# A change to a kernel

A Trainium2 kernel in raw Bass. Each change is traced through the code before it is run; then its result is given, and at the end why.

## The inputs

From the reference program:

~~~python
kernel_name = 'mk_vit_tower_cls_d1_tok_img256_r4_d1f86f'
~~~

The reference program's inputs, by name, type and shape:

~~~text
x: float32 [64, 64, 64, 1]
cls_tok: float32 [1, 1, 64]
L0_tok_p_w: float32 [3, 32]
L0_tok_p_b: float32 [32]
L0_tok_fw1: float32 [4, 32, 32, 12, 12, 2]
L0_tok_fw2: float32 [4, 32, 32, 12, 12, 2]
L0_tok_w_w: float32 [4, 32, 32]
L0_tok_w_b: float32 [4, 32]
L0_tok_bn_g: float32 [4, 32]
L0_tok_bn_b: float32 [4, 32]
L0_tok_q_w: float32 [32, 1]
L0_tok_q_b: float32 [1]
L0_attn_kln_weight: float32 [8, 1, 8]
L0_attn_kln_bias: float32 [8, 1, 8]
L0_attn_vln_weight: float32 [8, 1, 8]
L0_attn_vln_bias: float32 [8, 1, 8]
L0_ffn_router_w: float32 [8, 64]
L0_ffn_w1: float32 [8, 64, 64]
L0_ffn_b1: float32 [8, 64]
L0_ffn_w2: float32 [8, 64, 64]
L0_ffn_b2: float32 [8, 64]
~~~

## The kernel

This version passes the check below. Parts that the changes do not touch are left out, as marked.

~~~python
import numpy as np
import concourse.bass as bass
from concourse import mybir
from contextlib import ExitStack
BATCH, SIDE, CHANNELS, LAYERS = 64, 64, 32, 4
KX_HALF, KY = 12, 12
KX = 2 * KX_HALF
POSITIONS = SIDE * SIDE
QUAD = 4
QUADS = BATCH // QUAD
PAIRS = QUADS // 2
FEATURE_ROWS = 3
BN_EPS = 1e-5
HEADS, HEAD_DIM = 8, 8
DIM = HEADS * HEAD_DIM
EXPERTS = 8
TOKENS = SIDE + 1
LN_EPS = 1e-5
SLOTS = BATCH // 2 + 1
# ... lines 20 to 25 left out
    for half in range(2):
# ... lines 27 to 66 left out
def tower_kernel(nc, images, p_rows, p_cols, mode_w, conv_w, layer_cols, q_cols, cls_tok, head_rows,
# ... lines 68 to 74 left out
    half_d = nc.dram_tensor("half_inverse", [KY * 2, 4, 16, BATCH * CHANNELS], fp32, kind="Internal").ap()
    tok_d = nc.dram_tensor("token_maps", [BATCH, 8, 512], fp32, kind="Internal").ap()
    ctx = ExitStack()
    with ctx:
        def sem(name):
            return ctx.enter_context(nc.semaphore(name))
        def sems(name, n=2):
            return [sem(f"{name}{i}") for i in range(n)]
# ... lines 83 to 94 left out
        ps = ctx.enter_context(nc.psum_tensor("ps", [128, 8, 512], fp32))
        top = [0]
# ... lines 97 to 99 left out
        def view(at, n):
            if at + n <= 2 * POSITIONS:
                return inputs[:, at:at + n]
            if at + n <= AT_ARENA:
                return modes_region[:, at - 2 * POSITIONS:at - 2 * POSITIONS + n]
            return arena[:, at - AT_ARENA:at - AT_ARENA + n]
        at_in = take(2 * POSITIONS)
        at_modes = take(MODES)
        at_map = take(2 * POSITIONS)
# ... lines 109 to 111 left out
        at_img = take(POSITIONS)
        at_half = take(2 * 2048)
        vin = [view(at_in + s * POSITIONS, POSITIONS) for s in range(2)]
        vmap = [view(at_map + s * POSITIONS, POSITIONS) for s in range(2)]
# ... lines 116 to 155 left out
        estage = [view(take(128), 128) for _ in range(2)]
        mv = view(take(2), 2)
        tiny = view(take(8), 8)
        sc, sh = view(take(1), 1), view(take(1), 1)
# ... lines 160 to 166 stand in the diff
        layer_in = sem("layer_in")
        t_ready = sem("t_ready")
        t_prod = sem("t_prod")
        e_copied = sems("e_copied")
        f_in = sems("f_in")
        f_high, f_low = sem("f_high"), sem("f_low")
        t_split = sem("t_split")
        r_copied = sems("r_copied")
        g_high, g_low = sem("g_high"), sem("g_low")
        ld = [sems("ld_a"), sems("ld_b")]
        relu_done = sem("relu_done")
        transposed = sem("transposed")
        dft_full = sem("dft_full")
        part_a, part_v = sem("part_a"), sem("part_v")
        xs_full = sem("xs_full")
        modes_a, modes_v = sem("modes_a"), sem("modes_v")
        w_in = sems("w_in", 4)
        signed = sem("signed")
        mix_full = sems("mix_full")
        mix_ev = sems("mix_ev")
        mix_st = sems("mix_st")
        kx_in = sems("kx_in")
        ix_full = sems("ix_full")
        ix_ev = sems("ix_ev")
        ix_st = sems("ix_st")
        g_in = sems("g_in")
        out_full = sems("out_full")
        out_ev = sems("out_ev")
        stat_done = sems("stat_done")
        map_st = sems("map_st")
        bn_v, bn_p, bn_s = sem("bn_v"), sem("bn_p"), sem("bn_s")
        bn_ready = sem("bn_ready")
        vchain = sem("vchain")
        proj_full, proj_ev, proj_st = sems("proj_full"), sems("proj_ev"), sems("proj_st")
        passed = sem("passed")
        from_one = [dft_full, xs_full, modes_a, modes_v, *out_ev, *stat_done, *map_st, *proj_ev, *proj_st]
        def past(n):
            return n + 1
        at_tail = at_small - 4 * SLOTS - 3 * SLOTS * HEADS
        COLS = SLOTS * DIM
        MAPS = (BATCH // 2) * DIM
        TCOLS = SLOTS * 128
        tok = lambda n=COLS: view(take(n), n)
        as_slots = lambda t: t.rearrange("p (s d) -> p s d", d=DIM)
        as_heads = lambda t: t.rearrange("p (g d) -> p g d", d=HEAD_DIM)
        bf16 = mybir.dt.bfloat16
        top[0] = at_modes
        h0, n1, dev, sq, kk, vk, hsum = (tok() for _ in range(7))
        hrows = view(take(256), 256)
        router = view(take(EXPERTS), EXPERTS)
        w1 = view(take(512), 512)
        w2 = view(take(256), 256).rearrange("p (e d) -> p e d", d=DIM)
        b1 = view(take(4), 4)
        b2 = view(take(DIM), DIM)
        picks = view(take(512), 512)
# ... lines 222 to 228 stand in the diff
        assert top[0] <= at_tail
        h1, n2 = kk, vk
        outt = view(at_modes + 4 * COLS, 2048 + 128)
        top[0] = 0
# ... lines 233 to 235 left out
        n2r = take_r(TCOLS)
        w1h, w1l, rth, rtl = take_r(512), take_r(512), take_r(EXPERTS), take_r(EXPERTS)
        kvm = hid[1][:, 0:4096]
        kvc = view(take(DIM), DIM)
        clst = view(take(DIM), DIM)
        assert top[0] <= at_modes
        comb3 = h0[:, 1320:2112].rearrange("p (s e) -> p s e", e=24)
        s1, s2, s3, s4 = (view(at_tail + SLOTS * i, SLOTS) for i in range(4))
        g1, g2, g3 = (view(at_tail + 4 * SLOTS + SLOTS * HEADS * i, SLOTS * HEADS) for i in range(3))
        tok_in = sem("tok_in")
        ln_sum, ln_root = sem("ln_sum"), sem("ln_root")
        n1_ready, kv_ready = sem("n1_ready"), sem("kv_ready")
# ... lines 248 to 268 stand in the diff
        def wait_full(eng, k):
            eng.wait_ge(job_full[k % 2], k // 2 + 1)
        def wait_evacuated(eng, k):
            eng.wait_ge(job_ev[k % 2], k // 2 + 1)
        def sync_constants(sp):
            sp.dma_start(as_slots(h0)[:, BATCH // 2, :], cls_tok.broadcast_to([128, DIM])).then_inc(tok_in, 16)
            sp.dma_start(hrows.rearrange("p (a d) -> p a d", a=4),
                         head_rows.unsqueeze(0).broadcast_to([128, 4, DIM])).then_inc(tok_in, 16)
            for i in range(2):
                rows = slice(64 * i, 64 * i + 64)
                sp.dma_start(router[rows], router_t).then_inc(tok_in, 16)
                sp.dma_start(w1[rows].rearrange("p (e f) -> p e f", e=EXPERTS), w1_t).then_inc(tok_in, 16)
            sp.dma_start(w2, w2_rows).then_inc(tok_in, 16)
            sp.dma_start(b1, b1_cols).then_inc(tok_in, 16)
# ... lines 283 to 294 stand in the diff
                sp.wait_ge(out_ready, i + 1)
                for e in range(2):
                    sp.dma_start(out[32 * i + e:32 * i + 32:2, 1:TOKENS, :].rearrange("s t d -> t s d"),
                                 o[64 * e:64 * e + 64, 16 * i:16 * i + 16, :]).then_inc(stored, 16)
            sp.wait_ge(out_ready, 3)
            sp.dma_start(out[:, 0, :], o[0:BATCH, BATCH // 2, :]).then_inc(stored, 16)
# ... lines 301 to 309 stand in the diff
                    .then_inc(ln_root, 1)
            else:
                nc.scalar.activation(g3[:, hd], g2[:, hd], ACT.Sqrt, bias=0.0, scale=1.0 / (HEAD_DIM - 1))\
                    .then_inc(ln_root, 1)
        def scalar_tokens(act):
            def evac(k, dst, rows, width):
                wait_full(act, k)
# ... lines 317 to 330 stand in the diff
            nc.scalar.activation(g2, g1, ACT.Exp).then_inc(exp_out, 1)
            def gelu(p):
                for i, (at, n) in enumerate(PARTS):
                    k = up_job(p, i)
                    wait_full(act, k)
                    src = ps[:, bank(k):bank(k) + 4, :].rearrange("p b n -> p (b n)")[:, 0:n]
                    nc.scalar.activation(hid[p][:, at:at + n], src, ACT.Gelu, bias=b1[:, p:p + 1])\
                        .then_inc(job_ev[k % 2], 1)
            for p in range(EXPERTS // 2 - 1):
                gelu(p)
            for i, (at, n) in enumerate(PARTS):
                evac(J_CT + i, combt[0:24, at:at + n], 24, n).then_inc(job_ev[(J_CT + i) % 2], 1)
            gelu(EXPERTS // 2 - 1)
            evac(J_OUT, outt[:, 0:2048], 128, 2048).then_inc(job_ev[J_OUT % 2], 1)
            evac(J_OUT + 1, outt[0:64, 2048:2176], 64, 128).then_inc(job_ev[(J_OUT + 1) % 2], 1)
        def tensor_tokens(pe):
            def begin(k):
                pe.wait_ge(job_ev[k % 2], k // 2)
            def cols(k, rows, width):
                return ps[rows, bank(k):bank(k) + 4, :].rearrange("p b n -> p (b n)")[:, 0:width]
            def turn(k, tiles, source, rows):
                begin(k)
                for i, t in enumerate(tiles):
                    last = nc.tensor.transpose(cols(k, rows, 2048)[:, 128 * i:128 * i + 128], source[:, t, :],
                                               ident)
                last.then_inc(job_full[k % 2], 1)
            groups = (range(0, 16), range(16, 32), range(32, 33))
            low, high = slice(0, 64), slice(64, 128)
# ... lines 359 to 368 stand in the diff
                             stop=True).then_inc(job_full[J_KVC % 2], 1)
            for e, k in ((0, J_KV), (1, J_KV2)):
                begin(k)
                rows = slice(64 * e, 64 * e + 64)
                for t in range(BATCH // 2):
                    last = nc.tensor.matmul(cols(k, low, 2048)[:, 64 * t:64 * t + 64], k3[rows, t, :],
                                            v3[rows, t, :], start=True, stop=True)
                last.then_inc(job_full[k % 2], 1)
            wait_evacuated(pe, J_KV)
            wait_evacuated(pe, J_KV2)
            for k, tiles in ((J_ATT, groups[0]), (J_ATT2, groups[1])):
                begin(k)
                for i, t in enumerate(tiles):
# ... lines 382 to 386 left out
                last.then_inc(job_full[k % 2], 1)
            begin(J_CLS)
            for b in range(BATCH):
# ... lines 390 to 392 left out
            last.then_inc(job_full[J_CLS % 2], 1)
            wait_evacuated(pe, J_CLS)
            begin(J_CLST)
# ... lines 396 to 402 stand in the diff
                        last = nc.tensor.matmul(cols(k, rows, 2048)[:, 128 * j:128 * j + 128], as_slots(n2)[:, t, :],
                                                ident, start=True, stop=True)
                last.then_inc(job_full[k % 2], 1)
# ... lines 406 to 408 left out
            begin(J_LOG)
            for t in range(SLOTS):
                for i, part in enumerate((rth, rtl)):
                    last = nc.tensor.matmul(cols(J_LOG, slice(0, 128), 264)[:, 8 * t:8 * t + 8],
                                            n2r[:, 128 * t:128 * t + 128], part, start=(i == 0), stop=(i == 1))
            last.then_inc(job_full[J_LOG % 2], 1)
            def up(p):
                for i, (at, n) in enumerate(PARTS):
                    k = up_job(p, i)
                    begin(k)
                    for j, part in enumerate((w1h, w1l)):
                        for c in range(0, n, 512):
                            w = min(512, n - c)
                            last = nc.tensor.matmul(ps[:, bank(k) + c // 512, 0:w], part[:, 128 * p:128 * p + 128],
                                                    n2r[:, at + c:at + c + w], start=(j == 0), stop=(j == 1))
                    last.then_inc(job_full[k % 2], 1)
            for p in range(EXPERTS // 2 - 1):
                up(p)
            pe.wait_ge(split_ready, 1)
            for i, tiles in enumerate(groups):
                turn(J_CT + i, tiles, comb3, slice(0, 24))
# ... lines 430 to 457 stand in the diff
                                           outt[:, 128 * c:128 * c + 128], ident)
            last.then_inc(job_full[(J_OUT + 2) % 2], 1)
            begin(J_OUT + 3)
            nc.tensor.transpose(cols(J_OUT + 3, slice(0, 128), 64), outt[0:64, 2048:2176], ident[0:64, 0:64])\
                .then_inc(job_full[(J_OUT + 3) % 2], 1)
        def vector_first_norms(dve, link, a, n, k):
            sl, hd = spans(a, n)
            at = slice(DIM * a, DIM * (a + n))
            x3, d3, q3 = (as_slots(t)[:, sl, :] for t in (h0, dev, sq))
            wide = lambda t: t[:, sl].unsqueeze(2).broadcast_to([128, n, DIM])
            link(nc.vector.reduce_sum(s1[:, sl], x3, AX.X))
            link(nc.vector.tensor_scalar(s4[:, sl], s1[:, sl], 1.0 / DIM, None, ALU.mult))
            link(nc.vector.tensor_tensor(d3, x3, wide(s4), ALU.subtract))
            link(nc.vector.tensor_tensor(sq[:, at], dev[:, at], dev[:, at], ALU.mult))
            nc.vector.reduce_sum(s2[:, sl], q3, AX.X).then_inc(ln_sum, 1)
            dve.wait_ge(ln_root, k)
            link(nc.vector.reciprocal(s4[:, sl], s3[:, sl]))
            link(nc.vector.tensor_tensor(as_slots(n1)[:, sl, :], d3, wide(s4), ALU.mult))
            nc.vector.tensor_tensor(hsum[:, at], h0[:, at], n1[:, at], ALU.add).then_inc(n1_ready, 1)
            n3, d3, q3 = (as_heads(t)[:, hd, :] for t in (n1, dev, sq))
            wide = lambda t: t[:, hd].unsqueeze(2).broadcast_to([128, n * HEADS, HEAD_DIM])
            link(nc.vector.reduce_sum(g1[:, hd], n3, AX.X))
            link(nc.vector.tensor_scalar(g2[:, hd], g1[:, hd], 1.0 / HEAD_DIM, None, ALU.mult))
            link(nc.vector.tensor_tensor(d3, n3, wide(g2), ALU.subtract))
            link(nc.vector.tensor_tensor(sq[:, at], dev[:, at], dev[:, at], ALU.mult))
            nc.vector.reduce_sum(g2[:, hd], q3, AX.X).then_inc(ln_sum, 1)
            dve.wait_ge(ln_root, k + 1)
            link(nc.vector.tensor_scalar(g1[:, hd], g3[:, hd], LN_EPS, None, ALU.add))
            link(nc.vector.reciprocal(g2[:, hd], g1[:, hd]))
            link(nc.vector.tensor_tensor(q3, d3, wide(g2), ALU.mult))
            row = lambda i: hrows[:, 64 * i:64 * i + 64].unsqueeze(1).broadcast_to([128, n, DIM])
            k3, v3, q3 = (as_slots(t)[:, sl, :] for t in (kk, vk, sq))
            link(nc.vector.tensor_tensor(k3, q3, row(0), ALU.mult))
            nc.vector.tensor_tensor(v3, q3, row(2), ALU.mult)
            link(nc.vector.tensor_tensor(k3, k3, row(1), ALU.add))
            last = nc.vector.tensor_tensor(v3, v3, row(3), ALU.add)
            if a == BATCH // 2:
                link(last)
                last = nc.vector.tensor_scalar(vk[:, MAPS:COLS], vk[:, MAPS:COLS], 1.0 / 64, None, ALU.mult)
            last.then_inc(kv_ready, 1)
        def vector_chain(dve, links):
            def link(ins):
                links[0] += 1
# ... lines 501 to 510 stand in the diff
            for whole, high, low in ((w1, w1h, w1l), (router, rth, rtl)):
                nc.vector.tensor_copy(high, whole).then_inc(parted, 1)
                dve.wait_ge(parted, 1 if whole is w1 else 3)
                nc.vector.tensor_tensor(low, whole, high.bitcast(fp32), ALU.subtract).then_inc(parted, 1)
            heads = lambda n: head_mask[0:64].unsqueeze(1).broadcast_to([64, n, DIM])
            wait_full(dve, J_KVC)
            link(nc.vector.tensor_tensor(kvc[0:64], ps[0:64, bank(J_KVC), 0:64], head_mask[0:64], ALU.mult))
            dve.sem_inc(job_ev[J_KVC % 2], 1)
            for k, at in ((J_KV, 0), (J_KV2, 2048)):
                wait_full(dve, k)
                src = ps[0:64, bank(k):bank(k) + 4, :].rearrange("p b (i d) -> p (b i) d", d=DIM)
                dst = kvm[0:64, at:at + 2048].rearrange("p (i d) -> p i d", d=DIM)
                link(nc.vector.tensor_tensor(dst, src, heads(32), ALU.mult))
                nc.vector.tensor_tensor(dst, dst, kvc[0:64].unsqueeze(1).broadcast_to([64, 32, DIM]), ALU.add)\
                    .then_inc(job_ev[k % 2], 1)
            def last_norm(i, a, n):
                x3, d3, q3 = (as_slots(t)[:, a:a + n, :] for t in (h1, dev, sq))
                at = slice(DIM * a, DIM * (a + n))
                wide = lambda t: t[:, a:a + n].unsqueeze(2).broadcast_to([128, n, DIM])
                link(nc.vector.reduce_sum(s1[:, a:a + n], x3, AX.X))
                link(nc.vector.tensor_scalar(s4[:, a:a + n], s1[:, a:a + n], 1.0 / DIM, None, ALU.mult))
# ... lines 532 to 538 stand in the diff
                wait_full(dve, k)
                nc.vector.tensor_tensor(h1[:, at:at + 1024], ps[:, bank(k):bank(k) + 2, :]
                                        .rearrange("p b n -> p (b n)"), hsum[:, at:at + 1024], ALU.add)\
                    .then_inc(job_ev[k % 2], 1)
                wait_evacuated(dve, k)
# ... lines 544 to 555 stand in the diff
                nc.vector.tensor_tensor(n2r[64:128, at:at + n], src, n2r[64:128, at:at + n].bitcast(fp32),
                                        ALU.subtract).then_inc(job_ev[k % 2], 1)
            wait_full(dve, J_LOG)
            e3 = lambda t: t.rearrange("p (s e) -> p s e", e=EXPERTS)
            wide = lambda t: t.unsqueeze(2).broadcast_to([128, SLOTS, EXPERTS])
            fall = falling.unsqueeze(1).broadcast_to([128, SLOTS, EXPERTS])
            logits = ps[:, bank(J_LOG), 0:SLOTS * EXPERTS]
            link(nc.vector.reduce_max(s1, e3(logits), AX.X))
            nc.vector.tensor_tensor(e3(g1), e3(logits), wide(s1), ALU.subtract).then_inc(job_ev[J_LOG % 2], 1)
# ... lines 565 to 570 left out
            first, other, key = e3(h0[:, 0:264]), e3(h0[:, 264:528]), e3(h0[:, 528:792])
            second, flag = e3(h0[:, 792:1056]), e3(h0[:, 1056:1320])
# ... lines 573 to 583 left out
            link(nc.vector.tensor_tensor(flag, first, second, ALU.add))
# ... lines 585 to 589 left out
            def three(value, rest, half, outs):
                link(nc.vector.tensor_copy(half, value))
                link(nc.vector.tensor_copy(outs[0], half))
                link(nc.vector.tensor_tensor(rest, value, half, ALU.subtract))
                link(nc.vector.tensor_copy(half, rest))
                link(nc.vector.tensor_copy(outs[1], half))
                link(nc.vector.tensor_tensor(rest, rest, half, ALU.subtract))
                link(nc.vector.tensor_copy(outs[2], rest))
            three(flag, key, e3(n1[:, 0:132].bitcast(bf16)), [comb3[:, :, 8 * i:8 * i + 8] for i in range(3)])
            three(b2[0:24], n1[0:24, 132:196], n1[0:24, 196:228].bitcast(bf16), [t[0:24] for t in b2p])
# ... lines 600 to 612 stand in the diff
                here = slice(1024 * i, 1024 * i + 1024)
                nc.vector.tensor_tensor(as_slots(dev[:, here]), turned[:, i], as_slots(hsum[:, here]), ALU.add)\
                    .then_inc(out_ready, 1)
            wait_full(dve, J_OUT + 3)
            nc.vector.tensor_tensor(dev[:, MAPS:COLS], ps[:, bank(J_OUT + 3), 0:64], hsum[:, MAPS:COLS], ALU.add)\
# ... lines 618 to 625 left out
        def half(tile, h):
            return tile[:, 2048 * h:2048 * h + 2048]
        def y_step(l, q):
            return 1 + QUADS * (l - 1) + q
        def x_step(l, q):
            return 1 + QUADS * l + q
        def input_use(p, it):
            return PAIRS * p + it
# ... lines 634 to 640 left out
        def _(sp):
            for s in from_one:
                sp.sem_inc(s, 1)
            for dst, src in ((img[0:BATCH, :], images), (fy.rearrange("p h n -> p (h n)"), fy_d), (fx, fx_d),
                             (ix[0:96, :], ix_d), (iy[0:96, :], iy_d), (masks, masks_d), (qcols, q_cols),
                             (pcol[0:32, :], p_cols), (p0, p_rows[0:1, :].broadcast_to([128, 32]))):
                sp.dma_start(dst, src).then_inc(tables_in, 16)
# ... lines 648 to 650 left out
            sp.dma_start(prow[BATCH:BATCH + FEATURE_ROWS, :], p_rows[1:4, :]).then_inc(grids_in, 16)
            def layer_tables(l):
                for j in range(QUAD):
                    src = conv_w[l] if isinstance(l, int) else \
                        conv_w[bass.ds(l, 1), :, :].rearrange("a c o -> (a c) o")
                    sp.dma_start(wbd[32 * j:32 * j + 32, 32 * j:32 * j + 32], src).then_inc(layer_in, 16)
                src = layer_cols[l] if isinstance(l, int) else \
                    layer_cols[bass.ds(l, 1), :, :].rearrange("a p n -> (a p) n")
                sp.dma_start(lcols, src).then_inc(layer_in, 16)
            def weights(l, ky):
                src = mode_w[l, ky] if isinstance(l, int) else \
# ... lines 662 to 664 left out
            def mix(l):
# ... lines 666 to 681 left out
                sp.wait_ge(dft_full, past(2 * y_step(l, QUADS)))
                apart(sp)
                weights(l, 3)
                for p in range(KY // 2):
# ... lines 686 to 688 left out
                    for m in range(2):
                        for ri in range(2):
                            k = ri * KX + m * KX_HALF
                            sp.dma_start(mixed_d[k:k + KX_HALF, p, :, :].rearrange("k o n -> o k n"),
                                         view(at_map + POSITIONS + p % 2 * 1536, 1536)
                                         [64 * m + 32 * ri:64 * m + 32 * ri + 32]
                                         .rearrange("o (k n) -> o k n", n=2 * BATCH)).then_inc(mix_st[p % 2], 16)
# ... lines 696 to 705 left out
            def g_load(q, s):
                for x in range(4):
                    src = half_d[:, x, :, bass.ds(q * 128, 128)]
                    sp.dma_start(gtile[s][24 * x:24 * x + 24], src).then_inc(g_in[s], 16)
            def input_load(l, q, s, h):
                sp.dma_start(half(vin[s], h), raw_half(l - 1, q, h)).then_inc(ld[s][h], 16)
            def output_pass(l, first):
# ... lines 713 to 723 left out
                def steps(it, more):
                    for s in range(2):
                        q = 2 * it + s
                        for h in range(2):
# ... lines 728 to 731 left out
                            elif more:
                                sp.wait_ge(out_full[h], QUADS * l + q + 1)
# ... lines 734 to 736 left out
                            else:
                                if h == 0:
                                    sp.wait_ge(map_st[s], past(32 * (PAIRS * l + 1)))
                                sp.wait_ge(out_full[h], QUADS * l + q + 1)
                                apart(sp)
                                input_load(l + 1, s, s, h)
                            sp.wait_ge(out_ev[h], past(QUADS * l + q + 1))
                            sp.dma_start(raw_half(l, q, h), half(vmap[s], h)).then_inc(map_st[s], 16)
# ... lines 745 to 747 left out
            def spectrum_pass(l):
                for ky in range(AHEAD - 1):
                    weights(l, ky)
                for s in range(2):
                    sp.wait_ge(map_st[s], past(32 * PAIRS * l))
# ... lines 753 to 758 left out
                for h in range(2):
                    sp.wait_ge(transposed, 2 * y_step(l, QUADS - 2) + h + 1)
                    apart(sp)
                    input_load(l, 0, 0, h)
                sp.wait_ge(transposed, 2 * y_step(l, QUADS - 1) + 2)
# ... lines 764 to 771 left out
            for ky in range(AHEAD - 1):
                weights(0, ky)
            mix(0)
            output_pass(0, True)
            with sp.Fori(1, LAYERS) as l:
                spectrum_pass(l)
                layer_tables(l)
                mix(l)
                output_pass(l, False)
            for s in range(2):
# ... lines 782 to 801 stand in the diff
            def part_evac(l, q, s, c, halves=(0, 1)):
                for h in halves:
                    act.wait_ge(dft_full, past(2 * c + h + 1))
                    if h == 0 and not isinstance(c, int):
                        act.wait_ge(xs_full, past(x_step(l, q) - 1))
                    for ri in range(2):
                        src = ps[0:64, 2 * h:2 * h + 2, 0:384].rearrange("p b (c n) -> p n b c", c=4)
                        last = nc.scalar.copy(
                            part[s][64 * ri:64 * ri + 64, :, 16 * h:16 * h + 16:2]
                            .rearrange("p k (b c) -> p k b c", c=4), src[:, 48 * ri:48 * ri + 48])
                    last.then_inc(part_a, 1)
            def modes_evac(q, s, c):
                act.wait_ge(xs_full, past(c + 1))
                for j in range(2):
                    for ri in range(2):
                        src = ps[32 * j:32 * j + 32, 4 + 2 * s:6 + 2 * s, 0:288]\
                            .rearrange("p h (y r x) -> p h y r x", y=6, r=2)[:, :, :, ri, :]
                        dst = modes[32 * ri:32 * ri + 32, :, :, bass.ds(QUAD * q + j, 1)]\
# ... lines 820 to 822 left out
            def relu(p, it, s, h):
                act.wait_ge(ld[s][h], 16 * (input_use(p, it) + 1))
# ... lines 825 to 843 left out
            def map_evac(l, it, s, h):
                act.wait_ge(out_full[h], QUADS * l + 2 * it + s + 1)
                if h == 0:
                    act.wait_ge(map_st[s], past(32 * (PAIRS * l + it)))
                    act.wait_ge(stat_done[s], past(PAIRS * l + it))
                nc.scalar.copy(half(vmap[s], h).rearrange("p (b n) -> p b n", b=4), ps[:, 4 * h:4 * h + 4, :])\
                    .then_inc(out_ev[h], 1)
            def norm_root(l):
                act.wait_ge(bn_p, 2 * l + 2)
                nc.scalar.activation(tiny[:, 3:4], ps[:, 1, 0:1], ACT.Sqrt, bias=eps_col).then_inc(bn_s, 1)
            act.wait_ge(zeroed, 5)
            part_evac(0, 0, 0, 0)
            act.wait_ge(xs_full, past(1))
# ... lines 857 to 888 left out
            with act.Fori(1, LAYERS) as l:
# ... lines 890 to 908 left out
                with act.Fori(0, PAIRS - 2) as it:
                    for s in range(2):
                        spectrum(l, it, s, True)
                for q in range(QUADS - 4, QUADS):
                    spectrum(l, q // 2, q % 2, q + 3 < QUADS)
# ... lines 914 to 922 left out
                            relu(2 * l - 1, it + n // 4, n % 4 // 2, n % 2)
                with act.Fori(0, PAIRS - 1) as it:
                    output(l, it, False)
# ... lines 926 to 946 stand in the diff
            def y_transform(l, q, s, c):
                pe.wait_ge(transposed, 2 * c + 2)
                blocks = vmap[s].rearrange("p (h d m) -> p h d m", h=2, d=16)
                for h in range(2):
# ... lines 951 to 958 left out
            def x_transform(l, q, s, c, x):
                pe.wait_ge(part_a, 2 * c + 2)
                pe.wait_ge(part_v, 2 * c + 2)
                if not isinstance(x, int):
                    pe.wait_ge(modes_a, past(x - 1))
                    pe.wait_ge(modes_v, past(x - 1))
# ... lines 965 to 969 left out
            def mix(l):
                pe.wait_ge(modes_a, past(x_step(l, QUADS)))
                pe.wait_ge(modes_v, past(x_step(l, QUADS)))
# ... lines 973 to 995 left out
            def map_out(l, it, s, stationary, source, ready):
                for h in range(2):
                    ready(h)
                    pe.wait_ge(out_ev[h], past(QUADS * l + 2 * it + s))
# ... lines 1000 to 1007 left out
                    if h == 0:
                        pe.wait_ge(g_in[s], 64 * (PAIRS * l + it + 1))
# ... lines 1010 to 1014 left out
            def norm_sums(l):
                for h in range(2):
                    pe.wait_ge(out_ev[h], past(QUADS * (l + 1)))
# ... lines 1018 to 1030 left out
            pe.wait_ge(modes_a, past(1))
            pe.wait_ge(modes_v, past(1))
            with pe.Fori(0, PAIRS) as it:
                for s in range(2):
                    pe.wait_ge(e_copied[s], it + 1)
                    pe.wait_ge(modes_a, past(2 * it + s))
                    pe.wait_ge(modes_v, past(2 * it + s))
# ... lines 1038 to 1042 left out
            def first_output(it, u):
                for s in range(2):
# ... lines 1045 to 1047 left out
                    for h in range(2):
                        pe.wait_ge(out_ev[h], past(q))
# ... lines 1050 to 1073 left out
            with pe.Fori(1, LAYERS) as l:
                pe.wait_ge(bn_ready, l)
                y_transform(l, 0, 0, y_step(l, 0))
                with pe.Fori(0, PAIRS - 1) as it:
# ... lines 1078 to 1081 left out
                y_transform(l, QUADS - 1, 1, y_step(l, QUADS - 1))
                for s in range(2):
                    x_transform(l, QUADS - 2 + s, s, y_step(l, QUADS - 2 + s), x_step(l, QUADS - 2 + s))
                pe.wait_ge(layer_in, 80 * (l + 1))
                mix(l)
                with pe.Fori(0, PAIRS) as it:
                    for s in range(2):
                        halves = 2 * (QUADS * (2 * l - 1) + 2 * it + s)
                        map_out(l, it, s, wbd, vin[s], lambda h: pe.wait_ge(relu_done, halves + h + 1))
                norm_sums(l)
# ... lines 1092 to 1107 stand in the diff
            links = [0]
            def link(ins):
                links[0] += 1
                ins.then_inc(vchain, 1)
                dve.wait_ge(vchain, links[0])
            def part_evac(l, q, s, c, halves=(0, 1)):
                for h in halves:
                    dve.wait_ge(dft_full, past(2 * c + h + 1))
                    if h == 0 and not isinstance(c, int):
                        dve.wait_ge(xs_full, past(x_step(l, q) - 1))
                    for ri in range(2):
                        src = ps[64:128, 2 * h:2 * h + 2, 0:384].rearrange("p b (c n) -> p n b c", c=4)
                        last = nc.vector.tensor_copy(
                            part[s][64 * ri:64 * ri + 64, :, 16 * h + 1:16 * h + 16:2]
                            .rearrange("p k (b c) -> p k b c", c=4), src[:, 48 * ri:48 * ri + 48])
                    last.then_inc(part_v, 1)
            def modes_evac(q, s, c):
                dve.wait_ge(xs_full, past(c + 1))
                for j in range(2, 4):
                    for ri in range(2):
                        src = ps[32 * j:32 * j + 32, 4 + 2 * s:6 + 2 * s, 0:288]\
# ... lines 1129 to 1137 left out
            def block_transpose(l, q, s, c, h):
                dve.wait_ge(relu_done, 2 * (QUADS * (2 * l - 2) + q) + h + 1)
                if h == 0:
                    dve.wait_ge(dft_full, past(2 * c - 2))
                xs = slice(32 * h, 32 * h + 32)
                nc.vector.transpose(y_rows(vmap[s])[:, xs], x_y(vin[s])[:, xs]).then_inc(transposed, 1)
# ... lines 1144 to 1161 left out
            def statistics(l, it, s):
                for h in range(2):
                    dve.wait_ge(out_ev[h], past(QUADS * l + 2 * it + s + 1))
# ... lines 1165 to 1170 left out
            def norm(l):
                for s in range(2):
                    dve.wait_ge(stat_done[s], past(PAIRS * (l + 1)))
# ... lines 1174 to 1204 left out
            nc.vector.transpose(y_rows(vmap[0]), x_y(img)).then_inc(transposed, 2)
# ... lines 1206 to 1214 left out
            dve.wait_ge(xs_full, past(1))
# ... lines 1216 to 1229 left out
            def expanded(it, more):
                for s in range(2):
                    dve.wait_ge(xs_full, past(x_step(0, 2 * it + s) + 1))
# ... lines 1233 to 1275 left out
            with dve.Fori(1, LAYERS) as l:
                for s in range(2):
                    dve.wait_ge(map_st[s], past(32 * PAIRS * l))
# ... lines 1279 to 1296 left out
            dve.wait_ge(bn_ready, LAYERS)
            link(nc.vector.tensor_tensor(tiny[:, 1:2], sc, qcols[:, 0:1], ALU.mult))
            link(nc.vector.tensor_scalar(proj, image_of, tiny[:, 1:2], None, ALU.mult))
            nc.vector.tensor_scalar(tiny[:, 7:8], qcols[:, 0:1], 1.0 / QUAD, None, ALU.mult).then_inc(bn_v, 1)
            dve.wait_ge(bn_p, 2 * LAYERS + 1)
# ... lines 1302 to 1342 left out
~~~

## The check

Each version is built for the chip and then run in the instruction-level simulator with its race detector on. The run must end, and the outputs must be finite and agree with the reference within bounds. A version can fail by a data race, a semaphore race, a deadlock, NaN or inf, wrong values, a read of memory that it has not written, or a refusal by the build. The simulator fills memory that was never written with NaN and refuses most reads of bytes that still belong to an earlier tile. The race detector takes semaphore waits and drains, with what follows from them, as order. Queue order serves between TensorE's matmuls and transposes, except in the row-tile case below; on another engine it does not order a compute instruction's write after an earlier compute instruction's read, whatever the distance. It also counts as data races, when nothing orders them, two engines on one PSUM bank and 32-partition quadrant, reads included; two matmuls from different row tiles of one tiling mode into one bank and quadrant; and two Pool instructions in which different Q7 cores both read or both write the same 16 partitions, the cores being counted from each operand's start partition. A wait on an engine's compute instruction covers its earlier compute instructions. Most reads of SBUF or PSUM bytes last written under another tensor's name are refused, padding included.

## Change 1, to the kernel above

~~~diff
--- before.py
+++ after.py
@@ -160,7 +160,7 @@
         proj = view(take(32), 32)
         qbias = view(take(1), 1)
         eps_col = view(take(1), 1)
-        hrow = [view(at_map + s * 1024, 1024) for s in range(2)]
+        hrow = [view(at_img + s * 1024, 1024) for s in range(2)]
         tables_in = sem("tables_in")
         zeroed = sem("zeroed")
         grids_in = sem("grids_in")
@@ -222,7 +222,7 @@
         pick = view(take(256), 256).bitcast(bf16)
         b2p = [view(take(DIM // 2), DIM // 2).bitcast(bf16) for _ in range(3)]
         assert top[0] <= at_map
-        top[0] = at_map + 2048
+        top[0] = at_map
         n1t = view(take(TCOLS), TCOLS)
         hid = [n1t] + [view(take(TCOLS), TCOLS) for _ in range(EXPERTS // 2 - 1)]
         combt = view(take(TCOLS // 2), TCOLS // 2).bitcast(bf16)
@@ -248,21 +248,25 @@
         n2_ready = sem("n2_ready")
         job_full = sems("job_full")
         job_ev = sems("job_ev")
-        tok_st = sem("tok_st")
+        tok_st = sems("tok_st", 5)
         n2_high = sem("n2_high")
         parted = sem("parted")
         exp_out = sem("exp_out")
+        spread_full, spread_ev = sem("spread_full"), sem("spread_ev")
         split_ready = sem("split_ready")
         out_ready = sem("out_ready")
         stored = sem("stored")
         (J_N1T, J_N1T2, J_N1C, J_KVC, J_KV, J_KV2, J_ATT, J_ATT2, J_CLS, J_CLST, J_N2T, J_N2T2, J_N2C, J_LOG,
          J_UP) = range(15)
         J_CT = J_UP + 9
-        J_BC = J_CT + 6
-        J_OUT = J_BC + 12
+        J_OUT = J_CT + 6
+        SPREAD = tuple((c, min(1024, TCOLS - c)) for c in range(0, TCOLS, 1024))
         def up_job(p, i):
             return J_UP + 3 * p + i + (3 if p == 3 else 0)
-        QUARTER = BATCH // 8
+        PROJECTED = [QUADS - 2, QUADS - 1, *range(QUADS - 2)]
+        GROUPS = ((14, 2), (0, 4), (4, 4), (8, 4), (12, 2))
+        ENDS = (2, 6, 10, 14, 16)
+        NORMED = ((BATCH // 2, 1), *((2 * a, 2 * n) for a, n in GROUPS))
         PARTS = ((0, 2048), (2048, 2048), (4096, 128))
         def bank(k):
             return 4 * (k % 2)
@@ -283,12 +287,13 @@
             sp.dma_start(picks[0:24], picks_d).then_inc(tok_in, 16)
             for i in range(3):
                 sp.dma_start(b2[8 * i:8 * i + 8], b2_rows).then_inc(tok_in, 16)
-        def quarter_load(sp, c):
+        def group_load(sp, c):
+            quad, n = GROUPS[c]
             for s in range(2):
-                sp.wait_ge(proj_st[s], past(64 * 2 * (c + 1)))
-            sp.dma_start(as_slots(h0)[:, QUARTER * c:QUARTER * c + QUARTER, :],
-                         tok_d[16 * c:16 * c + 16].rearrange("(s e) r (u y) -> (e r u) s y", e=2, y=DIM))\
-              .then_inc(tok_st, 16)
+                sp.wait_ge(proj_st[s], past(64 * ENDS[c] // 2))
+            sp.dma_start(as_slots(h0)[:, 2 * quad:2 * (quad + n), :],
+                         tok_d[QUAD * quad:QUAD * (quad + n)].rearrange("(s e) r (u y) -> (e r u) s y", e=2, y=DIM))\
+              .then_inc(tok_st[c], 16)
         def sync_tokens(sp):
             o = as_slots(dev)
             for i in range(2):
@@ -301,9 +306,9 @@
             sp.wait_ge(stored, 80)
         def spans(a, n):
             return slice(a, a + n), slice(HEADS * a, HEADS * (a + n))
-        def first_roots(act, a, n, which):
-            step = 2 * (0 if a == BATCH // 2 else 1 + a // QUARTER) + which + 1
-            sl, hd = spans(a, n)
+        def first_root(act, i):
+            sl, hd = spans(*NORMED[i // 2])
+            which, step = i % 2, i + 1
             act.wait_ge(ln_sum, step)
             if which == 0:
                 nc.scalar.activation(s3[:, sl], s2[:, sl], ACT.Sqrt, bias=eps_col, scale=1.0 / DIM)\
@@ -317,14 +322,15 @@
                 src = ps[0:rows, bank(k):bank(k) + 4, :].rearrange("p b n -> p (b n)")[:, 0:width]
                 return nc.scalar.copy(dst, src)
             def last_root(i, a, n):
-                act.wait_ge(ln_sum, 11 + i)
+                act.wait_ge(ln_sum, 2 * len(NORMED) + 1 + i)
                 nc.scalar.activation(s3[:, a:a + n], s2[:, a:a + n], ACT.Sqrt, bias=eps_col, scale=1.0 / DIM)\
                     .then_inc(ln_root, 1)
             for k, (at, n) in zip((J_N1T, J_N1T2, J_N1C), PARTS):
                 evac(k, n1t[0:64, at:at + n], 64, n).then_inc(job_ev[k % 2], 1)
             last_root(0, 0, 16)
             evac(J_CLS, clst[0:64], 64, BATCH).then_inc(job_ev[J_CLS % 2], 1)
-            last_root(1, 16, 17)
+            last_root(1, 16, 16)
+            last_root(2, 32, 1)
             for k, (at, n) in zip((J_N2T, J_N2T2, J_N2C), PARTS):
                 evac(k, n2r[:, at:at + n], 128, n).then_inc(n2_high, 1)
             wait_evacuated(act, J_LOG)
@@ -359,10 +365,10 @@
             for s in range(2):
                 pe.wait_ge(proj_ev[s], past(PAIRS))
             pe.wait_ge(tok_in, 16 * 12)
-            pe.wait_ge(n1_ready, 5)
+            pe.wait_ge(n1_ready, len(NORMED))
             for k, tiles in zip((J_N1T, J_N1T2, J_N1C), groups):
                 turn(k, tiles, as_slots(n1), low)
-            pe.wait_ge(kv_ready, 5)
+            pe.wait_ge(kv_ready, len(NORMED))
             k3, v3 = as_slots(kk), as_slots(vk)
             begin(J_KVC)
             nc.tensor.matmul(cols(J_KVC, low, 64), k3[low, BATCH // 2, :], v3[low, BATCH // 2, :], start=True,
@@ -396,7 +402,7 @@
             nc.tensor.transpose(cols(J_CLST, low, 64), clst[0:64], ident[0:64, 0:64])\
                 .then_inc(job_full[J_CLST % 2], 1)
             for i, (k, tiles) in enumerate(zip((J_N2T, J_N2T2, J_N2C), groups)):
-                pe.wait_ge(n2_ready, min(i, 1) + 1)
+                pe.wait_ge(n2_ready, i + 1)
                 begin(k)
                 for j, t in enumerate(tiles):
                     for rows in (low, high):
@@ -430,28 +436,42 @@
             up(EXPERTS // 2 - 1)
             for i in range(3):
                 wait_evacuated(pe, J_CT + i)
+            def second_layer(k, step, c, width, parts, first, last_one):
+                weights, tokens = step
+                for i, (at, n) in enumerate(parts):
+                    last = nc.tensor.matmul(ps[64 * i:64 * i + 64, bank(k) + c, 0:width], weights,
+                                            tokens[:, at + width * c:at + width * c + width], start=first,
+                                            stop=last_one)
+                return last
+            biases = [(b2p[i][0:24, :], combt[0:24]) for i in range(3)]
+            experts = [(w2[:, p, :], hid[p]) for p in range(EXPERTS // 2)]
+            begin(J_OUT)
+            pe.wait_ge(job_ev[(J_OUT + 1) % 2], (J_OUT + 1) // 2)
             for p in range(EXPERTS // 2):
-                for i, (at, n) in enumerate(PARTS):
-                    k = J_BC + 3 * p + i
-                    begin(k)
+                for j, (at, n) in enumerate(SPREAD):
+                    step = len(SPREAD) * p + j
+                    if step >= 2:
+                        pe.wait_ge(spread_ev, step - 1)
                     for c in range(0, n, 512):
                         w = min(512, n - c)
-                        last = nc.tensor.matmul(ps[:, bank(k) + c // 512, 0:w], pick[0:24, 128 * p:128 * p + 128],
+                        last = nc.tensor.matmul(ps[:, bank(J_OUT + 1) + 2 * (step % 2) + c // 512, 0:w],
+                                                pick[0:24, 128 * p:128 * p + 128],
                                                 combt[0:24, at + c:at + c + w], start=True, stop=True)
-                    last.then_inc(job_full[k % 2], 1)
-            wait_evacuated(pe, J_BC + 11)
-            wait_evacuated(pe, J_BC + 10)
-            for k, width, parts in ((J_OUT, 512, PARTS[0:2]), (J_OUT + 1, 128, PARTS[2:3])):
-                begin(k)
-                steps = [(w2[:, p, :], hid[p][:]) for p in range(EXPERTS // 2)]
-                steps += [(b2p[i3][0:24, :], combt[0:24]) for i3 in range(3)]
-                for j, (weights, tokens) in enumerate(steps):
-                    for c in range(parts[0][1] // width):
-                        for i, (at, n) in enumerate(parts):
-                            last = nc.tensor.matmul(ps[64 * i:64 * i + 64, bank(k) + c, 0:width], weights,
-                                                    tokens[:, at + width * c:at + width * c + width],
-                                                    start=(j == 0), stop=(j == len(steps) - 1))
-                last.then_inc(job_full[k % 2], 1)
+                    last.then_inc(spread_full, 1)
+                    if j < 4:
+                        if p == 0:
+                            for i, bias in enumerate(biases):
+                                second_layer(J_OUT, bias, j, 512, PARTS[0:2], i == 0, False)
+                        else:
+                            pe.wait_ge(spread_ev, len(SPREAD) * p)
+                            second_layer(J_OUT, experts[p - 1], j, 512, PARTS[0:2], False, False)
+            pe.wait_ge(spread_ev, len(SPREAD) * (EXPERTS // 2))
+            for j in range(4):
+                last = second_layer(J_OUT, experts[-1], j, 512, PARTS[0:2], False, True)
+            last.then_inc(job_full[J_OUT % 2], 1)
+            for i, step in enumerate(biases + experts):
+                last = second_layer(J_OUT + 1, step, 0, 128, PARTS[2:3], i == 0, i == 6)
+            last.then_inc(job_full[(J_OUT + 1) % 2], 1)
             begin(J_OUT + 2)
             for c in range(16):
                 last = nc.tensor.transpose(cols(J_OUT + 2, slice(0, 128), 2048)[:, 128 * c:128 * c + 128],
@@ -501,10 +521,10 @@
                 ins.then_inc(vchain, 1)
                 dve.wait_ge(vchain, links[0])
             dve.wait_ge(tok_in, 16 * 12)
-            vector_first_norms(dve, link, BATCH // 2, 1, 1)
-            for c in range(4):
-                dve.wait_ge(tok_st, 16 * (c + 1))
-                vector_first_norms(dve, link, QUARTER * c, QUARTER, 3 + 2 * c)
+            for i, (a, n) in enumerate(NORMED):
+                if i:
+                    dve.wait_ge(tok_st[i - 1], 16)
+                vector_first_norms(dve, link, a, n, 2 * i + 1)
             for s in range(2):
                 dve.wait_ge(proj_full[s], PAIRS)
                 dve.wait_ge(proj_st[s], past(64 * PAIRS))
@@ -532,7 +552,7 @@
                 link(nc.vector.tensor_tensor(d3, x3, wide(s4), ALU.subtract))
                 link(nc.vector.tensor_tensor(sq[:, at], dev[:, at], dev[:, at], ALU.mult))
                 nc.vector.reduce_sum(s2[:, a:a + n], q3, AX.X).then_inc(ln_sum, 1)
-                dve.wait_ge(ln_root, 11 + i)
+                dve.wait_ge(ln_root, 2 * len(NORMED) + 1 + i)
                 link(nc.vector.reciprocal(s4[:, a:a + n], s3[:, a:a + n]))
                 nc.vector.tensor_tensor(as_slots(n2)[:, a:a + n, :], d3, wide(s4), ALU.mult).then_inc(n2_ready, 1)
             def attended(k, at):
@@ -544,12 +564,13 @@
             attended(J_ATT, 0)
             last_norm(0, 0, 16)
             attended(J_ATT2, 1024)
+            last_norm(1, 16, 16)
             link(nc.vector.tensor_copy(h1[:, MAPS:COLS], hsum[:, MAPS:COLS]))
             wait_full(dve, J_CLST)
             nc.vector.tensor_tensor(h1[0:BATCH, MAPS:COLS], hsum[0:BATCH, MAPS:COLS], ps[0:64, bank(J_CLST), 0:64],
                                     ALU.add).then_inc(job_ev[J_CLST % 2], 1)
             wait_evacuated(dve, J_CLST)
-            last_norm(1, 16, 17)
+            last_norm(2, 32, 1)
             for i, (k, (at, n)) in enumerate(zip((J_N2T, J_N2T2, J_N2C), PARTS)):
                 dve.wait_ge(n2_high, i + 1)
                 src = ps[64:128, bank(k):bank(k) + 4, :].rearrange("p b n -> p (b n)")[:, 0:n]
@@ -600,13 +621,14 @@
             nc.vector.tensor_copy(pick[0:24], picks[0:24]).then_inc(split_ready, 1)
             nc.vector.tensor_tensor(hsum, h1, n2, ALU.add).then_inc(n2_ready, 1)
             for p in range(EXPERTS // 2):
-                for i, (at, n) in enumerate(PARTS):
-                    k = J_BC + 3 * p + i
-                    wait_full(dve, k)
-                    src = ps[:, bank(k):bank(k) + 4, :].rearrange("p b n -> p (b n)")[:, 0:n]
+                for j, (at, n) in enumerate(SPREAD):
+                    step = len(SPREAD) * p + j
+                    dve.wait_ge(spread_full, step + 1)
+                    b = bank(J_OUT + 1) + 2 * (step % 2)
+                    src = ps[:, b:b + 2, :].rearrange("p b n -> p (b n)")[:, 0:n]
                     nc.vector.tensor_tensor(hid[p][:, at:at + n], hid[p][:, at:at + n], src, ALU.mult)\
-                        .then_inc(job_ev[k % 2], 1)
-            dve.wait_ge(n2_ready, 3)
+                        .then_inc(spread_ev, 1)
+            dve.wait_ge(n2_ready, 4)
             wait_full(dve, J_OUT + 2)
             turned = ps[:, bank(J_OUT + 2):bank(J_OUT + 2) + 4, :].rearrange("p b (t h d) -> p h (b t) d", h=2, d=DIM)
             for i in range(2):
@@ -782,20 +804,20 @@
                 sp.wait_ge(map_st[s], past(32 * PAIRS * LAYERS))
             sp.wait_ge(bn_ready, LAYERS)
             sync_constants(sp)
-            for q in range(QUADS):
-                s, it = q % 2, q // 2
-                if q + 2 < QUADS:
+            for k, q in enumerate(PROJECTED):
+                s, it = k % 2, k // 2
+                if 2 <= k < QUADS - 2:
                     sp.wait_ge(proj_full[s], it + 1)
                     for h in range(2):
-                        input_load(LAYERS, q + 2, s, h)
+                        input_load(LAYERS, k, s, h)
                 sp.wait_ge(proj_ev[s], past(it + 1))
                 for c in range(4):
                     dst = tok_d[QUAD * q:QUAD * q + QUAD, c:c + 5:4, :]
                     sp.dma_start(dst, hrow[s][32 * c:32 * c + QUAD].rearrange("j (r n) -> j r n", r=2))\
                       .then_inc(proj_st[s], 16)
-                if q % 4 == 0 and q:
-                    quarter_load(sp, q // 4 - 1)
-            quarter_load(sp, 3)
+                if k in ENDS:
+                    group_load(sp, ENDS.index(k))
+            group_load(sp, len(GROUPS) - 1)
             sync_tokens(sp)
         @block.scalar
         def _(act):
@@ -926,21 +948,19 @@
                 output(l, PAIRS - 1, True)
                 norm_root(l)
             act.wait_ge(bn_v, 3 * LAYERS + 2)
-            for s in range(2):
-                act.wait_ge(map_st[s], past(32 * PAIRS * LAYERS))
-            for q in range(QUADS):
-                s, it = q % 2, q // 2
+            roots = [0]
+            for k in range(QUADS):
+                s, it = k % 2, k // 2
                 act.wait_ge(proj_full[s], it + 1)
                 act.wait_ge(proj_st[s], past(64 * it))
                 nc.scalar.activation(hrow[s].rearrange("p (r n) -> p r n", r=2), ps[:, 2 * s:2 * s + 2, :],
                                      ACT.Identity, bias=qbias).then_inc(proj_ev[s], 1)
-                if q == 1:
-                    first_roots(act, BATCH // 2, 1, 0)
-                    first_roots(act, BATCH // 2, 1, 1)
-                if q >= 4 and q % 2:
-                    first_roots(act, QUARTER * (q // 4 - 1), QUARTER, q // 2 % 2)
-            for k in range(2):
-                first_roots(act, QUARTER * 3, QUARTER, k)
+                for _ in range(2 if k == 1 else k % 2 if k > 2 else 0):
+                    first_root(act, roots[0])
+                    roots[0] += 1
+            while roots[0] < 2 * len(NORMED):
+                first_root(act, roots[0])
+                roots[0] += 1
             scalar_tokens(act)
         @block.tensor
         def _(pe):
@@ -1092,16 +1112,22 @@
             pe.wait_ge(bn_v, 3 * LAYERS + 1)
             nc.tensor.matmul(ps[:, 7, 0:1], tiny[:, 6:7].broadcast_to([128, 128]), tiny[:, 7:8], start=True, stop=True)\
                 .then_inc(bn_p, 1)
-            with pe.Fori(0, PAIRS) as it:
+            def project(source, it, s, h):
+                if h == 0:
+                    pe.wait_ge(proj_ev[s], past(it))
+                for n in range(4):
+                    last = nc.tensor.matmul(ps[32 * n:32 * n + 32, 2 * s + h, :], proj,
+                                            half(source, h)[:, 512 * n:512 * n + 512], start=True, stop=True)
+                if h:
+                    last.then_inc(proj_full[s], 1)
+            for s in range(2):
+                for h in range(2):
+                    project(vmap[s], 0, s, h)
+            with pe.Fori(1, PAIRS) as it:
                 for s in range(2):
                     for h in range(2):
-                        pe.wait_ge(ld[s][h], 16 * (input_use(2 * LAYERS - 2, it) + 1))
-                        if h == 0:
-                            pe.wait_ge(proj_ev[s], past(it))
-                        for n in range(4):
-                            last = nc.tensor.matmul(ps[32 * n:32 * n + 32, 2 * s + h, :], proj,
-                                                    half(vin[s], h)[:, 512 * n:512 * n + 512], start=True, stop=True)
-                    last.then_inc(proj_full[s], 1)
+                        pe.wait_ge(ld[s][h], 16 * input_use(2 * LAYERS - 2, it))
+                        project(vin[s], it, s, h)
             tensor_tokens(pe)
         @block.vector
         def _(dve):
~~~

### Trace

1. The hunks, in order.
 - `hrow` moves from `at_map` to `at_img`, and `n1t`, `hid`, `combt` start at `at_map` instead of `at_map + 2048`.
 - `tok_st` becomes five semaphores, and `spread_full`, `spread_ev` are new. `J_BC` goes, so `J_OUT = J_CT + 6`. Tables `SPREAD`, `PROJECTED`, `GROUPS`, `ENDS`, `NORMED` are added.
 - `group_load` replaces `quarter_load`, and `first_root(act, i)` replaces `first_roots`.
 - The last norm is cut into three parts (0–15, 16–31, 32), with `n2_ready` counts to match.
 - The expert tail has spread products in banks of `J_OUT + 1`, interleaved with the second layer in banks of `J_OUT`.
 - SP stores the projections in `PROJECTED` order. ACT loses its `map_st` wait. PE projects the first pair from `vmap` and the rest from `vin`.

2. Is the right quad in `vmap` when `project(vmap[s], 0, s, h)` reads it? `map_evac` writes `vmap[s]` for quad `2 * it + s`, so after it = 7 the contents are quads 14 and 15. `PROJECTED` begins 14, 15. Order: `norm_sums` makes PE wait `out_ev[h]` at `past(QUADS * (l + 1))`, behind the last `map_evac`. `proj` is covered by PE's wait on `bn_v`. The old operand was loaded from `raw_half`, which SP stored from the same `vmap` bytes, so the values agree.

3. Are the `vin` loads and `ld` counts still paired? The last output pass issues `input_load(l + 1, s, s, h)`, putting quads 0 and 1 in `vin`. These are for k = 2, 3.
 - The old wait at it = 0 was 16·(48+0+1) = 784; the new one at it = 1 is 16·(48+1) = 784.
 - SP at k = 2 waits `proj_full[0]` ≥ 2, meaning k = 2 has been projected, then loads quad 2 for k = 4, where `PROJECTED[4]` = 2.
 - At k = 13 it loads quad 13 for k = 15, where `PROJECTED[15]` = 13. At it = 7 PE waits 16·55: seven loads after the 48, namely the quad 0/1 load plus k = 2, 4, …, 12 for s = 0. The count closes.

4. Could `group_load`'s wait be met by increments of a later store? At k = 2 the stores for k = 2 have already been issued on `proj_st[0]`, and the wait is `past(64)`. The Trainium skill's DMA page warns about two transfers in flight sharing one semaphore. However, SP issued k = 2's stores only after `proj_ev[0]` at `past(2)`, and ACT's write for it = 1 waited `proj_st[0]` at `past(64)`. So k = 0's stores had landed before k = 2's were issued. The same argument holds at k = 6, 10 and 14.

5. Groups. `ENDS` 2, 6, 10, 14, 16 close quads 14–15, 0–3, 4–7, 8–11, 12–13, which are the entries of `GROUPS`. Slots `2 * quad : 2 * (quad + n)` give 28–31, 0–7, 8–15, 16–23, 24–27, the same as `NORMED[1:]`; all 32 slots are covered once. Each load has its own `tok_st[c]`, and DVE waits 16 on `tok_st[i - 1]`.

6. Can ACT stall on a root whose load needs a later projection? Roots 0 and 1 come at k = 1 and need only the class slot. Root 2 at k = 3 needs load 0, which SP issues after k = 2's stores; ACT has already done k = 2. Root 4 at k = 7 needs load 1 (after k = 6), root 6 at k = 11 load 2 (k = 10), root 8 at k = 15 load 3 (k = 14). That is nine roots, and the `while` loop does the remaining three, after ACT's k = 15. DVE passes `2 * i + 1`, and `first_root` waits `ln_sum` at i + 1. No cycle appears.

7. Does the moved `hrow` collide with anything live? ACT writes it after `proj_full`, which stands behind PE's `bn_v` wait and so behind earlier DVE work. `img`'s printed uses are the input load and the first transpose. Any other use of `img` is in omitted lines. Later tenants: `n1t` is written by ACT after job `J_N1T`, which needs `n1_ready` 6, hence all loads, hence all `proj_st`.

8. Does dropping ACT's `map_st` wait expose `n1t`, which now lies on `vmap`? SP waits `map_st` at `past(32 * PAIRS * LAYERS)` before any group load, and `n1t` follows all of those through `tok_st`, DVE and PE. PE's own `vmap` reads precede `J_N1T` on its queue. The chain closes the question.

9. Last norm. `ln_sum` and `ln_root` are both 12 after the six norms, and the new waits are 13, 14, 15. `last_norm(1, 16, 16)` needs ACT's root, which stands behind `evac(J_CLS…)`. PE's `begin(J_CLS)` needs `job_ev[0]` ≥ 4, whose last increment is `attended(J_ATT, 0)`, already done; so ACT advances. It reads `h1` slots 16–31, written by `attended(J_ATT2, 1024)`, which ends with `wait_evacuated`. The write into `n2` = `vk` comes after the KV jobs that read `vk`. PE waits `n2_ready` 1, 2, 3 for groups 0–15, 16–31, 32; the `hsum` increment makes 4, as DVE awaits.

10. Job numbers. `J_UP` = 14, `J_CT` = 23–25, p = 3 uses 26–28, `J_OUT` = 29. Banks: 29 → 4–7, 30 → 0–3, 31 → 4–7, 32 → 0–3. `begin(J_OUT)` waits `job_ev[1]` ≥ 14 (odd jobs 1–27), and the added wait is `job_ev[0]` ≥ 15 (even jobs 0–28). So every gelu and evacuation is complete before the tail, and DVE's multiply of `hid[p]` inherits that through `spread_full`.

11. Spread banks. Steps 0 and 1 fill banks 0–1 and 2–3. Step 2 waits `spread_ev` ≥ 1, the read of step 0; step 19 waits 18, meaning steps 0–17 read. DVE reads only `b:b + 2` after `spread_full` ≥ step + 1. `J_OUT` accumulates in 4–7, apart from DVE's reads. No bank and quadrant meets two engines.

12. Accumulation groups. For p = 0, bank 4 + j gets three bias products with `start` on i == 0 only, in both 64-row halves. Under the PSUM page of the Trainium skill, `first_mm` clears only the bank and the quadrants written, so the halves do not clear each other; spread matmuls with `start=True` are in other banks. For p = 1, 2, 3, expert p − 1 is added after `spread_ev` ≥ 5p, all five pieces scaled; expert 3 follows ≥ 20. The sum has three biases and four experts. The j = 4 piece (128 columns) has no part in `J_OUT`.

13. `J_OUT + 1` takes bank 0 after `spread_ev` ≥ 20, so all DVE reads are over. Seven steps, `start` at 0, `stop` at 6. `job_full[1]` reaches 15 for job 29 and `job_full[0]` 16 for job 30, matching `wait_full`. Jobs 31 and 32 need `job_ev` 15 and 16, supplied by ACT's two evacuations.

14. `outt` overlays `kk` and the first 64 columns of `vk`, which DVE reads for `hsum`. ACT writes it after job 29, behind `spread_ev` ≥ 20, and those DVE instructions come after `hsum`; the check says such a wait covers earlier ones. Operand kinds (bf16 `pick`, `b2p`, `combt`; `w2` with `hid`) are the pairs used before. Six more semaphores are small.

15. Weighing: no fault was found in the printed lines. The riskiest access is the direct read of `vmap` for quads 14 and 15 with `n1t` later on the same bytes; `pe.wait_ge(out_ev[h], past(QUADS * (l + 1)))` closes the first part, and SP's `map_st` wait before the group loads, with PE's own `vmap` reads ahead of `J_N1T` on its queue, closes the second. What remains is unseen use of the `at_img` stretch. The forecast is a pass.

Verdict before the run: it passes the check (chance of passing: 88 in 100).

### Result

The version passed the check.

## Why change 1 passed

A near version failed with a semaphore race:

~~~text
SemaphoreRace: SP (I-1039) increments semaphore 180:tok_st from 64 to 80 and is not ordered after DVE (I-5646)'s wait for it >= 64, which can be met by SP (I-1031) (incremented it to 64) and also by this update: on hardware the wait may pass after either.
~~~

From that version to this one:

~~~diff
--- before.py
+++ after.py
@@ -249,5 +249,5 @@
         job_full = sems("job_full")
         job_ev = sems("job_ev")
-        tok_st = sem("tok_st")
+        tok_st = sems("tok_st", 5)
         n2_high = sem("n2_high")
         parted = sem("parted")
@@ -294,5 +294,5 @@
             sp.dma_start(as_slots(h0)[:, 2 * quad:2 * (quad + n), :],
                          tok_d[QUAD * quad:QUAD * (quad + n)].rearrange("(s e) r (u y) -> (e r u) s y", e=2, y=DIM))\
-              .then_inc(tok_st, 16)
+              .then_inc(tok_st[c], 16)
         def sync_tokens(sp):
             o = as_slots(dev)
@@ -461,6 +461,6 @@
                     if j < 4:
                         if p == 0:
-                            for i, step in enumerate(biases):
-                                second_layer(J_OUT, step, j, 512, PARTS[0:2], i == 0, False)
+                            for i, bias in enumerate(biases):
+                                second_layer(J_OUT, bias, j, 512, PARTS[0:2], i == 0, False)
                         else:
                             pe.wait_ge(spread_ev, len(SPREAD) * p)
@@ -524,5 +524,5 @@
             for i, (a, n) in enumerate(NORMED):
                 if i:
-                    dve.wait_ge(tok_st, 16 * i)
+                    dve.wait_ge(tok_st[i - 1], 16)
                 vector_first_norms(dve, link, a, n, 2 * i + 1)
             for s in range(2):
~~~

The easiest place to break was the arrival of the token groups. The near version counted all five loads on one `tok_st`, with DVE waiting `16 * i`. The message names SP's increment from 64 to 80, not ordered after DVE's wait for 64.

The code shows why. The fourth load (`c` = 3, 48 to 64) is issued at k = 14, and DVE's wait for it precedes root 8. ACT runs root 8 only at k = 15, after that step's `proj_ev` increment. The fifth load needs only that evacuation and its stores, so nothing places it behind DVE's wait or behind the fourth load's completion.

The rule comes from the message: a wait must not be satisfiable by a later, unordered increment. The Trainium skill's DMA page agrees: two DMAs in flight on one semaphore can fill each other's count.

Here `.then_inc(tok_st[c], 16)` and `dve.wait_ge(tok_st[i - 1], 16)` give each load its own semaphore with one increment.

The kernel before the change also shared one `tok_st`. There `first_roots` for the third quarter stood at q = 13, behind DVE's wait for 48 and before the evacuations of 14 and 15 that the last load needed.

On a chip. No chip run of this version is shown, and a pass in the simulator leaves that open.

The trace in hindsight. The forecast was right. Step 5 decided it: "Each load has its own `tok_st[c]`". It did not ask what a shared count would permit, though step 6's schedule (root 8 at k = 15) held the answer, and step 15 ranked the `vmap` read as riskiest instead.

Step 7 is false in "Later tenants: `n1t`": `n1t` covers 4224 columns from `at_map`, while `take(2 * POSITIONS)` reserves 8192 there before `at_img`, assuming `take`, which is left out, allocates upward. The last `hid` tile and `combt` are the likely tenants.

Step 7 also left other users of `at_img` to omitted lines; the pass settles that doubt for the simulator.

To carry over. When a change regroups loads that share one counting semaphore, check for every wait that the next load's increment is ordered after it or after the increments it counted, the last pair included, or give each load its own semaphore.
